# A change to a kernel

A Trainium2 kernel in Tile for eight cores. Each change is traced through the code before it is run; then its result is given, and at the end why.

## The inputs

From the reference program:

~~~python
kernel_name = 'mk_sandwich_d1_jaxref_r8_2f93e9'
_drawn_inputs = setup_float32
def setup_float32(seed: int=0):
    np.random.seed(seed)
    _w = jnp.asarray
    def _L0_attn_setup():
        import math
        import jax, jax.numpy as jnp
        import numpy as np
        N_HEAD = 16
        key = jax.random.key(0)
        k1, k2, k3, k4 = jax.random.split(key, 4)
        B, T, C, R = (4, 256, 128, 64)
        std = 0.02
        return {'hidden_states': jax.random.normal(k1, (B, T, C), dtype=jnp.float32), 'W_basis': jax.random.normal(k2, (R, C), dtype=jnp.float32) * std, 'W_v': jax.random.normal(k3, (C, C), dtype=jnp.float32) * std, 'b_v': jnp.zeros((C,), dtype=jnp.float32), 'W_o': jax.random.normal(k4, (C, C), dtype=jnp.float32) * std, 'b_o': jnp.zeros((C,), dtype=jnp.float32)}
    _L0_attn_in = _L0_attn_setup()
    def _L0_ffn_setup():
        import jax, jax.numpy as jnp
        import numpy as np
        D_IN, D_HID = (128, 512)
        def _ternary(key, shape):
            return jax.random.randint(key, shape, -1, 2).astype(jnp.float32)
        def _tlin(x, w, s):
            return jnp.einsum('bsi,oi->bso', x, w) * s
        key = jax.random.key(0)
        ks = jax.random.split(key, 12)
        inv = lambda fan: 1.0 / np.sqrt(fan).astype(np.float32)
        return {'x': jax.random.normal(ks[0], (4, 256, D_IN), dtype=jnp.float32), 'w1_w': _ternary(ks[1], (D_HID, D_IN)), 'w1_s': jax.random.uniform(ks[2], (D_HID,), dtype=jnp.float32) * inv(D_IN), 'w2_w': _ternary(ks[3], (D_HID, D_IN)), 'w2_s': jax.random.uniform(ks[4], (D_HID,), dtype=jnp.float32) * inv(D_IN), 'h1_w': _ternary(ks[5], (D_HID, D_HID)), 'h1_s': jax.random.uniform(ks[6], (D_HID,), dtype=jnp.float32) * inv(D_HID), 'h2_w': _ternary(ks[7], (D_HID, D_HID)), 'h2_s': jax.random.uniform(ks[8], (D_HID,), dtype=jnp.float32) * inv(D_HID), 'w3_w': _ternary(ks[9], (D_IN, D_HID)), 'w3_s': jax.random.uniform(ks[10], (D_IN,), dtype=jnp.float32) * inv(D_HID)}
    _L0_ffn_in = _L0_ffn_setup()
    _d = {'L0_attn_hidden_states': _L0_attn_in['hidden_states'], 'L0_attn_W_basis': _L0_attn_in['W_basis'], 'L0_attn_W_v': _L0_attn_in['W_v'], 'L0_attn_b_v': _L0_attn_in['b_v'], 'L0_attn_W_o': _L0_attn_in['W_o'], 'L0_attn_b_o': _L0_attn_in['b_o'], 'L0_ffn_w1_w': _L0_ffn_in['w1_w'], 'L0_ffn_w1_s': _L0_ffn_in['w1_s'], 'L0_ffn_w2_w': _L0_ffn_in['w2_w'], 'L0_ffn_w2_s': _L0_ffn_in['w2_s'], 'L0_ffn_h1_w': _L0_ffn_in['h1_w'], 'L0_ffn_h1_s': _L0_ffn_in['h1_s'], 'L0_ffn_h2_w': _L0_ffn_in['h2_w'], 'L0_ffn_h2_s': _L0_ffn_in['h2_s'], 'L0_ffn_w3_w': _L0_ffn_in['w3_w'], 'L0_ffn_w3_s': _L0_ffn_in['w3_s']}
    _x0 = _d['L0_attn_hidden_states']
    _d['L0_attn_hidden_states'] = jax.random.normal(jax.random.fold_in(jax.random.key(0), 1), (8, 1024, 128), dtype=_x0.dtype)
    del _x0
    return _d
def setup_float32(seed=0):
    import zlib
    import numpy as np
    out = dict(_drawn_inputs(seed))
    spreads = {'L0_attn_b_v': (0.0, 0.1), 'L0_attn_b_o': (0.0, 0.1)}
    factors = {}
    for name, (base, spread) in spreads.items():
        noise = np.random.default_rng([zlib.crc32(name.encode()), seed]).standard_normal(out[name].shape)
        drawn = base * np.exp(spread * noise) if base else spread * noise
        out[name] = jnp.asarray(drawn.astype(out[name].dtype))
    for name, factor in factors.items():
        out[name] = (out[name] * factor).astype(out[name].dtype)
    return out
def setup_inputs():
    return {k: jnp.asarray(v).astype(jnp.bfloat16) for k, v in setup_float32(0).items()}
~~~

## The kernel

This version passes the check below.

~~~python
import math
from contextlib import ExitStack
import concourse.bass as bass
import concourse.tile as tile
from concourse import mybir
from concourse.libnrt import PhysicalAddress, get_dma_mask_from_physical, logical_to_physical_core_id
BF = mybir.dt.bfloat16
F32 = mybir.dt.float32
I32 = mybir.dt.int32
ACT = mybir.ActivationFunctionType
ALU = mybir.AluOpType
AX = mybir.AxisListType
ENG = mybir.EngineType
EPS = 1e-5
NEG = -1e30
BASIS_SAFE = 4.0
PIECES = [(0, 2), (2, 4), (4, 6), (6, 7), (7, 8)]
def input_shard_spec():
    rank = ("core_a", "core_b", "hbm")
    spec = {"L0_attn_hidden_states": (rank, None, None)}
    for nm in ("h1", "h2"):
        spec[f"L0_ffn_{nm}_w"] = (rank[1:], rank[0])
        spec[f"L0_ffn_{nm}_s"] = (rank[1:],)
    for nm in ("w1", "w2"):
        spec[f"L0_ffn_{nm}_w"] = (rank[1:], None)
        spec[f"L0_ffn_{nm}_s"] = (rank[1:],)
    return spec
def kernel(tc, ins, outs):
    nc = tc.nc
    x = ins["L0_attn_hidden_states"]
    out = outs[0]
    w = {k[3:]: v for k, v in ins.items()}
    with ExitStack() as es:
        const = es.enter_context(tc.tile_pool(name="const", bufs=1))
        work = es.enter_context(tc.tile_pool(name="work", bufs=4))
        small = es.enter_context(tc.tile_pool(name="small", bufs=8))
        psp = es.enter_context(tc.tile_pool(name="psp", bufs=8, space=bass.MemoryType.PSUM))
        dram = es.enter_context(tc.tile_pool(name="dram", bufs=1, space=bass.MemoryType.DRAM))
        es.enter_context(tc.manual_schedule(engines={ENG.PE, ENG.Activation, ENG.DVE, ENG.Pool, ENG.SP}))
        act, dve = nc.scalar.copy, nc.vector.tensor_copy
        def bank(nm, shape, dt=F32):
            return psp.tile(shape, dt, name=nm, tag="ps")
        x_sb = const.tile([128, 8, 128], BF, name="x_sb")
        xv = x[0].rearrange("(t p) c -> p t c", p=128)
        wb = const.tile([64, 128], BF, name="wb")
        wo = const.tile([128, 128], BF, name="wo")
        wv = const.tile([128, 128], BF, name="wv")
        hn = const.tile([128, 2, 256], BF, name="hn")
        wn = const.tile([128, 2, 128], BF, name="wn")
        w3n = const.tile([128, 512], BF, name="w3n")
        scl = const.tile([128, 4], BF, name="scl")
        vec = {}
        def load_vec(nm):
            vb = const.tile([128, 1], BF, name="vb_" + nm)
            nc.sync.dma_start(out=vb[:], in_=w[nm][:].rearrange("(p t) -> p t", t=1))
            vec[nm] = vb
        nc.scalar.preload_act_table_set("natural_log_exp_and_others")
        nc.sync.dma_start(out=x_sb[:, 0:2, :], in_=xv[:, 0:2, :])
        nc.sync.dma_start(out=x_sb[:, 2:4, :], in_=xv[:, 2:4, :])
        nc.sync.dma_start(out=wb[:], in_=w["attn_W_basis"][:, :])
        nc.sync.dma_start(out=wv[:], in_=w["attn_W_v"][:, :])
        nc.sync.dma_start(out=wo[:], in_=w["attn_W_o"][:, :])
        nc.sync.dma_start(out=x_sb[:, 4:8, :], in_=xv[:, 4:8, :])
        for i, nm in enumerate(("ffn_h1", "ffn_h2", "ffn_w1", "ffn_w2")):
            nc.sync.dma_start(out=scl[:, i:i + 1], in_=w[nm + "_s"][:].rearrange("(p t) -> p t", t=1))
        load_vec("attn_b_v")
        load_vec("attn_b_o")
        for i, nm in enumerate(("ffn_h1", "ffn_h2", "ffn_w1", "ffn_w2")):
            nc.sync.dma_start(out=hn[:, i, :] if i < 2 else wn[:, i - 2, :], in_=w[nm + "_w"][:, :])
        load_vec("ffn_w3_s")
        nc.sync.dma_start(out=w3n[:], in_=w["ffn_w3_w"][:, :])
        mine = const.tile([128, 640], BF, name="mine")
        wall = const.tile([128, 8, 640], BF, name="wall")
        half = nc.scalar.partition_id() // 4
        recvs = [const.tile([64 * (b - a), 8, 256], BF, name=f"recv{a}") for a, b in PIECES]
        cc = es.enter_context(tc.collective(replica_groups=[list(range(8))], shared_outs=[wall[:]] + [r[:] for r in recvs], sems=1 + len(PIECES)))
        warm = const.tile([128, 512], BF, name="warm")
        nc.vector.memset(warm[:], 0.0)
        ones = const.tile([128, 128], BF, name="ones")
        nc.vector.memset(ones[:], 1.0)
        neg = const.tile([128, 128], BF, name="neg")
        nc.vector.memset(neg[:], -1.0 / 128)
        epst = const.tile([128, 1], F32, name="epst")
        nc.vector.memset(epst[:], EPS)
        mhalf = const.tile([128, 2], F32, name="mhalf")
        nc.vector.memset(mhalf[:], -0.5)
        onef = const.tile([128, 1], F32, name="onef")
        nc.vector.memset(onef[:], 1.0)
        ident = const.tile([128, 128], BF, name="ident")
        nc.gpsimd.affine_select(out=ident[:], in_=ones[:], pattern=[[-1, 128]], compare_op=ALU.is_equal,
                                fill=0.0, base=0, channel_multiplier=1)
        cent = const.tile([128, 128], BF, name="cent")
        nc.gpsimd.affine_select(out=cent[:], in_=neg[:], pattern=[[-1, 128]], compare_op=ALU.not_equal,
                                fill=1.0 - 1.0 / 128, base=0, channel_multiplier=1)
        LT = const.tile([65, 1024], BF, name="LT")
        nc.gpsimd.memset(LT[64:65, 0:512], 1.0)
        nc.gpsimd.memset(LT[64:65, 512:1024], 0.0)
        LK = const.tile([65, 512], BF, name="LK")
        nc.gpsimd.memset(LK[64:65, :], 1.0)
        last = const.tile([128, 65], BF, name="last")
        nc.gpsimd.memset(last[:, 0:64], 0.0)
        nc.gpsimd.memset(last[:, 64:65], 1.0)
        va = const.tile([128, 8, 130], BF, name="va")
        nc.gpsimd.memset(va[:, :, 128:129], 1.0)
        def keep_warm(n, cols=512):
            wps = bank("warmps", [128, 512])
            for _ in range(n):
                nc.tensor.matmul(wps[:, 0:cols], lhsT=warm[:, 0:128], rhs=warm[:, 0:cols], start=True, stop=True)
        keep_warm(6)
        xT = const.tile([128, 1024], BF, name="xT")
        mv0 = const.tile([128, 8, 2], F32, name="mv0")
        rs0 = const.tile([128, 8], F32, name="rs0")
        lvw = const.tile([128, 192], BF, name="lvw")
        dg = const.tile([128, 8, 128], BF, name="dg")
        def x_stats(t0, t1):
            sts = []
            for t in range(t0, t1):
                st = small.tile([128, 6], F32, name="st0")
                nc.vector.bn_stats(out=st[:], in_=x_sb[:, t, :])
                sts.append(st)
            for t in range(t0, t1):
                nc.vector.bn_aggr(out=mv0[:, t, :], in_=sts[t - t0][:])
        def x_rstd(t0, t1):
            d = rs0[:, t0:t1]
            nc.scalar.activation(out=d, in_=mv0[:, t0:t1, 1], func=ACT.Ln, bias=epst[:])
            nc.scalar.activation(out=d, in_=d, func=ACT.Exp, scale=-0.5)
        def x_diag(t0, t1):
            for t in range(t0, t1):
                nc.vector.tensor_scalar(out=dg[:, t, :], in0=ident[:], scalar1=rs0[:, t:t + 1], scalar2=None, op0=ALU.mult)
        def x_cols_mm(t0, t1, ps=None):
            ps = ps or bank("xps", [128, 512])
            for t in range(t0, t1):
                u = t % 2
                nc.tensor.matmul(ps[:, u * 128:(u + 1) * 128], lhsT=x_sb[:, t, :], rhs=dg[:, t, :], start=True, stop=True)
            return ps
        def x_cols_copy(ps, t0, t1, eng):
            eng(xT[:, t0 * 128:t1 * 128], ps[:, 0:(t1 - t0) * 128])
        def latent(t0, t1, src=None):
            ps = bank("lps", [64, 512])
            n = (t1 - t0) * 128
            nc.tensor.matmul(ps[:, 0:n], lhsT=lvw[:, 0:64], rhs=xT[:, t0 * 128:t1 * 128] if src is None else src, start=True, stop=True)
            nc.scalar.copy(LT[0:64, t0 * 128:t1 * 128], ps[:, 0:n])
        vps = [None, None]
        vbias = const.tile([128, 128], F32, name="vbias")
        def values_bias():
            for b, rhs in (("v", woT), ("o", cent)):
                nc.tensor.matmul(wbps[:, 256:384], lhsT=vec["attn_b_" + b][:].to_broadcast([128, 128]), rhs=rhs[:], start=b == "v", stop=b == "o")
            nc.vector.tensor_copy(vbias[:], wbps[:, 256:384])
        def values_mm(c):
            for u in range(4):
                t = c * 4 + u
                nc.tensor.matmul(vps[c][:, u, :], lhsT=xT[:, t * 128:(t + 1) * 128], rhs=lvw[:, 64:192], start=True, stop=True)
        aps = bank("aps", [128, 512])
        wbps = bank("wbps", [128, 512])
        woT = const.tile([128, 128], BF, name="woT")
        wbT = const.tile([128, 64], BF, name="wbT")
        junk = const.tile([128, 128], BF, name="junk")
        nm = const.tile([128, 1], F32, name="negm")
        wvc = const.tile([128, 128], BF, name="wvc")
        gram = const.tile([64, 1], F32, name="gram")
        okm = const.tile([1, 1], I32, name="okm")
        def basis_gram():
            nc.tensor.matmul(wbps[0:64, 128:192], lhsT=lvw[:, 0:64], rhs=lvw[:, 0:64], start=True, stop=True)
            nc.scalar.activation(out=junk[0:64, 0:64], in_=wbps[0:64, 128:192], func=ACT.Square, accum_out=gram[:])
        def check_basis():
            nc.tensor.matmul(wbps[0:1, 192:193], lhsT=gram[:], rhs=onef[0:64, :], start=True, stop=True)
            nc.vector.tensor_scalar(out=okm[:], in0=wbps[0:1, 192:193], scalar1=BASIS_SAFE, scalar2=None, op0=ALU.is_le)
        xr = const.tile([128, 8, 128], BF, name="xr")
        xc = const.tile([128, 8, 128], BF, name="xc")
        xrc = const.tile([128, 8, 128], BF, name="xrc")
        xh = const.tile([128, 8, 128], BF, name="xh")
        dsc = const.tile([128, 4, 128], BF, name="dsc")
        def mu_of(c):
            return mv0[:, c * 4:c * 4 + 4, 0].unsqueeze(2).to_broadcast([128, 4, 128])
        def centred_rows(c):
            q = slice(c * 4, c * 4 + 4)
            nc.gpsimd.tensor_tensor(out=xc[:, q, :], in0=x_sb[:, q, :], in1=mu_of(c), op=ALU.subtract)
        def scale_diag():
            nc.gpsimd.tensor_tensor(out=dsc[:], in0=ident[:].unsqueeze(1).to_broadcast([128, 4, 128]),
                                    in1=scl[:].unsqueeze(2).to_broadcast([128, 4, 128]), op=ALU.mult)
        x_stats(0, 2)
        x_rstd(0, 2)
        nc.tensor.matmul(wbps[:, 0:64], lhsT=wb[:], rhs=ident[0:64, 0:64], start=True, stop=True)
        x_stats(2, 4)
        centred_rows(0)
        nc.scalar.activation(out=junk[:], in_=wv[:], func=ACT.Copy, scale=-1.0 / 128, accum_out=nm[:])
        nc.vector.tensor_copy(wbT[:], wbps[:, 0:64])
        x_rstd(2, 4)
        x_diag(0, 2)
        keep_warm(4, 128)
        nc.tensor.matmul(wbps[:, 64:128], lhsT=cent[:], rhs=wbT[:], start=True, stop=True)
        x_cols_copy(x_cols_mm(0, 2), 0, 2, act)
        nc.vector.tensor_copy(lvw[:, 0:64], wbps[:, 64:128])
        x_diag(2, 4)
        nc.scalar.activation(out=wvc[:], in_=wv[:], func=ACT.Identity, bias=nm[:])
        nc.tensor.matmul(aps[:, 0:128], lhsT=wo[:], rhs=cent[:], start=True, stop=True)
        keep_warm(3, 128)
        basis_gram()
        latent(0, 2)
        x_cols_copy(x_cols_mm(2, 4), 2, 4, act)
        x_stats(4, 8)
        nc.scalar.copy(woT[:], aps[:, 0:128])
        check_basis()
        keep_warm(4, 128)
        x_rstd(4, 8)
        x_diag(4, 8)
        latent(2, 4)
        scale_diag()
        nc.tensor.matmul(aps[:, 128:256], lhsT=wvc[:], rhs=woT[:], start=True, stop=True)
        nc.scalar.copy(lvw[:, 64:192], aps[:, 128:256])
        def values(t0, t1):
            u = t0 % 4
            nc.vector.tensor_tensor(out=va[:, t0:t1, 0:128], in0=vps[t0 // 4][:, u:u + t1 - t0, :],
                                    in1=vbias[:].unsqueeze(1).to_broadcast([128, t1 - t0, 128]), op=ALU.add)
        dw3 = const.tile([128, 128], BF, name="dw3")
        w3T = const.tile([128, 4, 128], BF, name="w3T")
        def share_banks():
            return bank("wt", [128, 512]), bank("wtw", [128, 256])
        def share_mm(ps, pw):
            for i in range(2):
                for k in range(2):
                    nc.tensor.matmul(ps[:, (i * 2 + k) * 128:(i * 2 + k + 1) * 128], lhsT=hn[:, i, k * 128:(k + 1) * 128], rhs=dsc[:, i, :],
                                     start=True, stop=True)
            for i in range(2):
                nc.tensor.matmul(pw[:, i * 128:(i + 1) * 128], lhsT=wn[:, i, :], rhs=dsc[:, 2 + i, :], start=True, stop=True)
        def latent_keys(c):
            nc.gpsimd.tensor_copy(LK[0:64, c:c + 256], LT[0:64, 512 + c:768 + c])
        def share_weights(pw):
            nc.scalar.copy(mine[:, 512:640], pw[:, bass.ds(half * 128, 128)])
            cc.remote_dma_broadcast_einops(wall[:], mine[:], remote_sem=cc.sems[0], repeat="R p f -> S p R f")
            cc.wait_inc(cc.sems[0], 16, acquire=[wall[:]])
        def hcols(layer, k, o):
            a = layer * 256 + (k % 2) * 128
            return wall[:, (k // 2) * 4 + o, a:a + 128]
        H1, H2 = 0, 1
        def prep_w3():
            ps = bank("w3p", [128, 4, 128])
            for i in range(4):
                nc.tensor.matmul(ps[:, i, :], lhsT=w3n[:, i * 128:(i + 1) * 128], rhs=dw3[:], start=True, stop=True)
            return ps
        pT = const.tile([128, 36 * 128], BF, name="pT")
        GROUPS = [[(0, 0, 1), (1, 0, 2)], [(2, 0, 3)], [(3, 0, 4)], [(4, 0, 4)], [(5, 0, 4)], [(4, 4, 5), (5, 4, 6)],
                  [(6, 0, 4)], [(7, 0, 4)], [(6, 4, 7)], [(7, 4, 8)]]
        pos = {}
        for grp in GROUPS:
            for j, i0, i1 in grp:
                for i in range(i0, i1):
                    pos[j, i] = len(pos) * 128
        def pblk(j, i, n=1):
            return pT[:, pos[j, i]:pos[j, i] + n * 128]
        xT2 = const.tile([128, 1024], BF, name="xT2")
        sall = const.tile([128, 8], F32, name="sall")
        hh = [const.tile([128, 4, 512], BF, name=f"hh{c}") for c in range(2)]
        ys = [None] * 4
        def lcol(t0, t1):
            return LT[0:64, t0 * 128:t1 * 128]
        def scores(gi):
            sk = bank("sk", [128, 512])
            first = GROUPS[gi][0]
            n = 0
            for j, i0, i1 in GROUPS[gi]:
                for i in range(i0, i1):
                    q, k = lcol(j, j + 1), lcol(i, i + 1)
                    if j >= 4:
                        q = LT[:, j * 128:(j + 1) * 128]
                        k = LT[:, i * 128:(i + 1) * 128] if i < 4 else LK[:, (i - 4) * 128:(i - 3) * 128]
                    nc.tensor.matmul(sk[:, n:n + 128], lhsT=k, rhs=q, start=True, stop=True)
                    n += 128
            nc.scalar.activation(out=pblk(first[0], first[1], n // 128), in_=sk[:, 0:n], func=ACT.Exp, scale=0.125)
        def masks(gi):
            for j, i0, i1 in GROUPS[gi]:
                if i1 == j + 1:
                    nc.gpsimd.affine_select(out=pblk(j, j), in_=pblk(j, j), pattern=[[1, 128]], compare_op=ALU.is_ge, fill=0.0, base=0,
                                            channel_multiplier=-1)
        def safe_scores(j, mq, mk, sq, sk):
            m2 = small.tile([128, 2], F32, name="m2")
            nb = (j + 4) // 4
            for b in range(nb):
                i0, i1 = b * 4, min(j + 1, b * 4 + 4)
                n = (i1 - i0) * 128
                nc.tensor.matmul(sq[:, 0:n], lhsT=lcol(j, j + 1), rhs=lcol(i0, i1), start=True, stop=i1 <= j)
                if i1 == j + 1:
                    nc.tensor.matmul(sq[:, n - 128:n], lhsT=ident[:], rhs=mq[:], start=False, stop=True)
                nc.vector.tensor_reduce(out=m2[:, b:b + 1], in_=sq[:, 0:n], axis=AX.X, op=ALU.max, negate=True)
            if nb == 2:
                nc.vector.tensor_tensor(out=m2[:, 0:1], in0=m2[:, 0:1], in1=m2[:, 1:2], op=ALU.min)
            dm = work.tile([128, 128], BF, name="dm")
            nc.vector.tensor_scalar(out=dm[:], in0=ident[:], scalar1=m2[:, 0:1], scalar2=None, op0=ALU.mult)
            if j >= 4:
                nc.tensor.matmul(sk[0:65, 0:128], lhsT=last[:], rhs=dm[:], start=True, stop=True)
                nc.vector.tensor_copy(LT[64:65, j * 128:(j + 1) * 128], sk[64:65, 0:128])
                return
            for b in range(nb):
                i0, i1 = b * 4, min(j + 1, b * 4 + 4)
                n = (i1 - i0) * 128
                for i in range(i0, i1):
                    sl = sk[:, (i - i0) * 128:(i - i0 + 1) * 128]
                    nc.tensor.matmul(sl, lhsT=lcol(i, i + 1), rhs=lcol(j, j + 1), start=True, stop=False)
                    nc.tensor.matmul(sl, lhsT=ones[:], rhs=dm[:], start=False, stop=i != j)
                    if i == j:
                        nc.tensor.matmul(sl, lhsT=ident[:], rhs=mk[:], start=False, stop=True)
                nc.scalar.activation(out=pblk(j, i0, i1 - i0), in_=sk[:, 0:n], func=ACT.Exp, scale=0.125)
        def attend(pr, lo=0, hi=8):
            if ys[pr] is None:
                ys[pr] = bank("y", [128, 2, 129])
            for u in range(2):
                j = pr * 2 + u
                for i in range(lo, min(j + 1, hi)):
                    nc.tensor.matmul(ys[pr][:, u, :], lhsT=pblk(j, i), rhs=va[:, i, 0:129], start=u == 0 and i == 0, stop=u == 1 and i == j)
        def sums(pr):
            nc.vector.tensor_copy(sall[:, pr * 2:pr * 2 + 2], ys[pr][:, :, 128])
        rsl = [const.tile([128, 2], F32, name=f"rs1{p}") for p in range(4)]
        rsm = [const.tile([128, 2], F32, name=f"rs2{p}") for p in range(4)]
        def pool_rstd(dst, var, eng=None):
            if eng:
                ve = small.tile([128, 2], F32, name="ve")[:, 0:var.shape[-1]]
                eng.tensor_scalar(out=ve, in0=var, scalar1=EPS, scalar2=None, op0=ALU.add)
                var = ve
            nc.gpsimd.tensor_tensor(out=dst, in0=var, in1=mhalf[:, 0:var.shape[-1]], op=ALU.pow)
        def act_rstd(dst, var):
            nc.scalar.activation(out=dst, in_=var, func=ACT.Ln, bias=epst[:])
            nc.scalar.activation(out=dst, in_=dst, func=ACT.Exp, scale=-0.5)
        def norm1(pr):
            mv = small.tile([128, 2, 2], F32, name="mv1")
            s = sall[:, pr * 2:pr * 2 + 2]
            s2 = small.tile([128, 2], F32, name="s2")
            sts = []
            for u in range(2):
                st = small.tile([128, 6], F32, name="st1")
                nc.vector.bn_stats(out=st[:], in_=ys[pr][:, u, 0:128])
                sts.append(st)
            nc.vector.scalar_tensor_tensor(out=s2[:], in0=s, scalar=EPS, in1=s, op0=ALU.mult, op1=ALU.mult)
            for u in range(2):
                nc.vector.bn_aggr(out=mv[:, u, :], in_=sts[u][:])
            nc.vector.tensor_tensor(out=s2[:], in0=s2[:], in1=mv[:, :, 1], op=ALU.add)
            pool_rstd(rsl[pr][:], s2[:])
        def add_rows(pr, u):
            t = pr * 2 + u
            nc.vector.scalar_tensor_tensor(out=xrc[:, t, :], in0=ys[pr][:, u, 0:128], scalar=rsl[pr][:, u:u + 1], in1=xc[:, t, :],
                                           op0=ALU.mult, op1=ALU.add)
        def row_stats(pr):
            var = small.tile([128, 2, 2], F32, name="mv2")
            sts = []
            for u in range(2):
                st = small.tile([128, 6], F32, name="st2")
                nc.vector.bn_stats(out=st[:], in_=xrc[:, pr * 2 + u, :])
                sts.append(st)
            return var, sts
        def row_var(var, sts):
            for u in range(2):
                nc.vector.bn_aggr(out=var[:, u, :], in_=sts[u][:])
        def norm2(c):
            a, b = c * 2, c * 2 + 1
            add_rows(a, 0)
            add_rows(a, 1)
            va_ = row_stats(a)
            add_rows(b, 0)
            row_var(*va_)
            add_rows(b, 1)
            pool_rstd(rsm[a][:], va_[0][:, :, 1], nc.vector)
            vb_ = row_stats(b)
            row_var(*vb_)
            if c == 0:
                act_rstd(rsm[b][:], vb_[0][:, :, 1])
            else:
                pool_rstd(rsm[b][:], vb_[0][:, :, 1], nc.vector)
        def normed_rows(pr, eng):
            for u in range(2):
                t = pr * 2 + u
                if eng == "dve":
                    nc.vector.tensor_scalar(out=xh[:, t, :], in0=xrc[:, t, :], scalar1=rsm[pr][:, u:u + 1], scalar2=None, op0=ALU.mult)
                else:
                    nc.gpsimd.tensor_tensor(out=xh[:, t, :], in0=xrc[:, t, :], in1=rsm[pr][:, u:u + 1].to_broadcast([128, 128]), op=ALU.mult)
        def normed_cols(pr, eng):
            tp = bank("tp", [128, 256], BF)
            for u in range(2):
                nc.tensor.transpose(tp[:, u * 128:(u + 1) * 128], xh[:, pr * 2 + u, :], ident[:])
            eng(xT2[:, pr * 256:(pr + 1) * 256], tp[:])
        def residual_rows(c):
            q = slice(c * 4, c * 4 + 4)
            nc.gpsimd.tensor_tensor(out=xr[:, q, :], in0=xrc[:, q, :], in1=mu_of(c), op=ALU.add)
        def glu(c, outs_=range(4)):
            cols = slice(c * 512, (c + 1) * 512)
            gs = []
            for o in outs_:
                p1 = bank("p1", [128, 512])
                nc.tensor.matmul(p1[:], lhsT=wall[:, o, 512:640], rhs=xT2[:, cols], start=True, stop=True)
                g = work.tile([128, 512], BF, name="g")
                nc.scalar.activation(out=g[:], in_=p1[:], func=ACT.Silu)
                p2 = bank("p2", [128, 512])
                nc.tensor.matmul(p2[:], lhsT=wall[:, 4 + o, 512:640], rhs=xT2[:, cols], start=True, stop=True)
                gs.append((c, o, p2, g))
            return gs
        def glu_ahead():
            ps = [(bank("p1", [128, 512]), bank("p2", [128, 512])) for _ in range(2)]
            for h in (slice(0, 256), slice(256, 512)):
                for o, pp in enumerate(ps):
                    for b, p in enumerate(pp):
                        nc.tensor.matmul(p[:, h], lhsT=wall[:, b * 4 + o, 512:640], rhs=xT2[:, h], start=True, stop=True)
            gs = []
            for o, (p1, p2) in enumerate(ps):
                g = work.tile([128, 512], BF, name="g")
                nc.scalar.activation(out=g[:], in_=p1[:], func=ACT.Silu)
                gs.append((0, o, p2, g))
            return gs
        def glu_mul(gs):
            for c, o, p2, g in gs:
                nc.vector.tensor_tensor(out=hh[c][:, o, :], in0=p2[:], in1=g[:], op=ALU.mult)
        def glu_half(s, o):
            p1, p2 = bank("p1", [128, 2, 256]), bank("p2", [128, 2, 256])
            for p, r in ((p1, 0), (p2, 4)):
                for i in range(2):
                    nc.tensor.matmul(p[:, i, :], lhsT=wall[:, r + o + i, 512:640], rhs=xT2[:, 512 + s:768 + s], start=True, stop=True)
            t = work.tile([128, 2, 256], F32, name="th")
            nc.scalar.activation(out=t[:], in_=p1[:], func=ACT.Tanh, scale=0.5)
            g = work.tile([128, 2, 256], F32, name="gm")
            nc.vector.scalar_tensor_tensor(out=g[:], in0=t[:], scalar=1.0, in1=p1[:], op0=ALU.add, op1=ALU.mult)
            if s and not o:
                b = work.tile([128, 2, 256], F32, name="gb")
                nc.scalar.activation(out=b[:], in_=p2[:], func=ACT.Copy, scale=0.5)
                p2 = b
            return s, o, g, p2
        def glu_half_mul(gs):
            s, o, g, b = gs
            dst = hh[1][:, o:o + 2, s:s + 256]
            if s and not o:
                nc.gpsimd.tensor_tensor(out=dst, in0=g[:], in1=b[:], op=ALU.mult)
            else:
                nc.vector.scalar_tensor_tensor(out=dst, in0=g[:], scalar=0.5, in1=b[:], op0=ALU.mult, op1=ALU.mult)
        scores(0)
        masks(0)
        vps[0] = bank("vps", [128, 4, 128])
        values_bias()
        scores(1)
        masks(1)
        scores(2)
        masks(2)
        xps = [bank("xps", [128, 256]) for _ in range(2)]
        for h in range(2):
            x_cols_mm(4 + h * 2, 6 + h * 2, xps[h])
        values_mm(0)
        wps = share_banks()
        flag = nc.values_load(okm[0:1, 0:1], engines=[ENG.PE, ENG.Activation, ENG.DVE, ENG.Pool, ENG.SP], min_val=0, max_val=1)
        with tc.If(flag == 0):
            xs = const.tile([128, 512], BF, name="xs")
            for h in range(2):
                nc.vector.tensor_copy(xs[:, h * 256:h * 256 + 256], xps[h][:])
            latent(4, 8, xs[:])
            mq = const.tile([128, 128], BF, name="mq")
            nc.gpsimd.memset(mq[:], 0.0)
            mk = const.tile([128, 128], BF, name="mk")
            nc.gpsimd.affine_select(out=mk[:], in_=mq[:], pattern=[[1, 128]], compare_op=ALU.is_ge,
                                    fill=NEG, base=0, channel_multiplier=-1)
            nc.gpsimd.affine_select(out=mq[:], in_=mq[:], pattern=[[-1, 128]], compare_op=ALU.is_ge,
                                    fill=NEG, base=0, channel_multiplier=1)
            sq, sk = bank("sq", [128, 512]), bank("sks", [128, 512])
            for j in range(8):
                safe_scores(j, mq, mk, sq, sk)
        x_cols_copy(xps[0], 4, 6, dve)
        x_cols_copy(xps[1], 6, 8, act)
        latent(4, 6)
        nc.gpsimd.tensor_tensor(out=dw3[:], in0=cent[:], in1=vec["ffn_w3_s"][:].to_broadcast([128, 128]), op=ALU.mult)
        latent_keys(0)
        values(0, 2)
        attend(0)
        values(2, 4)
        share_mm(*wps)
        nc.scalar.copy(mine[:, 0:512], wps[0][:])
        sums(0)
        norm1(0)
        attend(1)
        share_weights(wps[1])
        scores(3)
        sums(1)
        norm1(1)
        latent(6, 8)
        latent_keys(256)
        scores(4)
        vps[1] = bank("vps", [128, 4, 128])
        values_mm(1)
        scores(5)
        scores(6)
        scores(7)
        scores(8)
        norm2(0)
        scores(9)
        masks(5)
        masks(8)
        masks(9)
        nc.scalar.preload_act_table_set("silu_and_others")
        normed_rows(0, "dve")
        normed_rows(1, "dve")
        attend(2, 0, 4)
        attend(3, 0, 4)
        w3ps = prep_w3()
        normed_cols(0, dve)
        keep_warm(1)
        normed_cols(1, dve)
        values(4, 6)
        values(6, 8)
        dve(w3T[:], w3ps[:])
        centred_rows(1)
        residual_rows(0)
        o_sb = const.tile([128, 8, 128], BF, name="o_sb")
        a1 = [const.tile([128, 4, 512], BF, name=f"a1{c}") for c in range(2)]
        a2 = [const.tile([128, 4, 512], BF, name=f"a2{c}") for c in range(2)]
        def hidden_mm(src, wT, order, c0, n):
            ps = {}
            for o, k in order:
                if o not in ps:
                    ps[o] = bank("p", [128, 512])
                nc.tensor.matmul(ps[o][:, 0:n], lhsT=hcols(wT, k, o), rhs=src[:, k, c0:c0 + n], start=k == 0, stop=k == 3)
            return ps
        def hidden_act(ps, dst, c0, n, halves=False):
            for o, p in ps.items():
                d = dst[:, o, c0:c0 + n]
                if halves:
                    d = d.rearrange("p (u q) -> p q u", u=2)
                nc.scalar.activation(out=d, in_=p[:, 0:n], func=ACT.Gelu)
        def by_out(*outs_):
            return [(o, k) for o in outs_ for k in range(4)]
        def by_in(outs_, ks=range(4)):
            return [(o, k) for k in ks for o in outs_]
        def hidden(src, wT, dst, c0, n):
            for o in range(4):
                hidden_act(hidden_mm(src, wT, by_out(o), c0, n), dst, c0, n, True)
        xr2 = const.tile([128, 8, 128], BF, name="xr2")
        def regroup(t0, t1):
            rows = dram.tile([(t1 - t0) * 128, 128], BF, name=f"rows{t0}")
            nc.sync.dma_start(out=rows[:, :].rearrange("(t p) c -> p t c", p=128), in_=xr[:, t0:t1, :])
            nc.sync.dma_start(out=xr2[:, t0:t1, :], in_=rows[:, :].rearrange("(p u) c -> p u c", p=128))
        def regroup_halves():
            for u in range(2):
                nc.sync.dma_start(out=xr2[u * 64:u * 64 + 64, 6:8, :], in_=xr[u::2, 6:8, :])
        def project(t0, t1, piece):
            z = bank("z", [128, 2, 129])
            p0, p1 = piece
            n = p1 - p0
            if n == 1:
                nc.vector.memset(z[:, 0, 128:129], math.sqrt(128.0 * EPS))
            c = p0 // 4
            a = (p0 % 4) * 128
            for i, t in enumerate(range(t0, t1)):
                for k in range(4):
                    nc.tensor.matmul(z[:, i, 0:128], lhsT=a2[c][:, k, a:a + n * 128][:, t - p0::n], rhs=w3T[:, k, :], start=k == 0, stop=k == 3)
            return z, t0, t1, small.tile([128, 2], F32, name="rs3")
        def stats3(*zs):
            for z, t0, t1, rs in zs:
                n = t1 - t0
                mv = small.tile([128, 2, 2], F32, name="mv3")
                sts = []
                for i in range(n):
                    st = small.tile([128, 6], F32, name="st3")
                    nc.vector.bn_stats(out=st[:], in_=z[:, i, 0:128])
                    sts.append(st)
                for i in range(n):
                    nc.vector.bn_aggr(out=mv[:, i, :], in_=sts[i][:])
                pool_rstd(rs[:, 0:n], mv[:, 0:n, 1], nc.vector)
        def square3(zr):
            z, t0, t1, rs = zr
            sq = work.tile([128, 129], BF, name="sq3")
            var = small.tile([128, 1], F32, name="var3")
            nc.scalar.activation(out=sq[:], in_=z[:, 0, :], func=ACT.Square, scale=1.0 / math.sqrt(128.0), accum_out=var[:])
            pool_rstd(rs[:, 0:1], var[:])
        def rows3(zr):
            z, t0, t1, rs = zr
            for i, t in enumerate(range(t0, t1)):
                nc.vector.scalar_tensor_tensor(out=o_sb[:, t, :], in0=z[:, i, 0:128], scalar=rs[:, i:i + 1], in1=xr2[:, t, :], op0=ALU.mult, op1=ALU.add)
        def masks_to_root():
            tot = 0
            root = logical_to_physical_core_id(0, 0)
            for r in range(1, 8):
                tot += bin(get_dma_mask_from_physical(logical_to_physical_core_id(r, 0), root)).count("1")
            return tot
        arrivals = masks_to_root()
        def rows_of(a):
            return a.rearrange("(p u) c -> p u c", p=128)
        def send(*pieces):
            for arm in tc.SwitchCoreId([ENG.Pool], n=128):
                rank = arm.logical % 8
                if rank:
                    phys = logical_to_physical_core_id(arm.logical - rank, 0)
                    pa = PhysicalAddress.from_phys(phys)
                    for pi in pieces:
                        t0, t1 = PIECES[pi]
                        for u in range(1 if t1 - t0 > 1 else 2):
                            h = slice(0, 128) if t1 - t0 > 1 else slice(u * 64, u * 64 + 64)
                            dst = recvs[pi][:, rank, :].rearrange("p (u c) -> p u c", c=128)
                            cc.remote_dma(dst[:, u:u + t1 - t0, :], o_sb[h, t0:t1, :], remote_sem=cc.sems[1 + pi], pid=pa.pnc, routing_id=pa.rid,
                                          dma_engine_mask=get_dma_mask_from_physical(arm.pa.phys, phys))
        def store_own(pi, eng):
            t0, t1 = PIECES[pi]
            dst = out[0][t0 * 128:t1 * 128, :]
            if t1 - t0 > 1:
                for h in (slice(0, 64), slice(64, 128)) if pi < 2 else (slice(0, 128),):
                    eng.dma_start(out=rows_of(dst)[h], in_=o_sb[h, t0:t1, :])
            else:
                eng.dma_start(out=dst.rearrange("(q u) c -> u q c", u=2), in_=o_sb[:, t0, :])
        def store_others(pi):
            t0, t1 = PIECES[pi]
            cc.wait_inc(cc.sems[1 + pi], arrivals * (3 - t1 + t0), acquire=[recvs[pi][:]])
            for r0, r1 in ((1, 5), (5, 8)) if pi < 2 else ((1, 8),):
                nc.sync.dma_start(out=out[r0:r1, t0 * 128:t1 * 128, :].rearrange("r (p u) c -> p r (u c)", u=2), in_=recvs[pi][:, r0:r1, :])
        def collect(*pieces):
            for arm in tc.SwitchCoreId([ENG.Pool, ENG.SP], n=128):
                if arm.logical % 8 == 0:
                    if 0 in pieces:
                        cc.wait_entry_barrier(synchronizes=[r[:] for r in recvs])
                    for pi in pieces:
                        store_others(pi)
        regroup(0, 2)
        regroup(2, 4)
        gs = glu_ahead()
        attend(2, 4)
        gs += glu(0, (2,))
        attend(3, 4)
        glu_mul(gs + glu(0, (3,)))
        nc.scalar.preload_act_table_set("gelu_and_others")
        for pr in (2, 3):
            sums(pr)
            norm1(pr)
        norm2(1)
        hidden_act(hidden_mm(hh[0], H1, by_in((0, 1), (0, 1)) + by_in((2, 3), (0, 1)) + [(o, k) for o in range(4) for k in (2, 3)], 0, 512),
                   a1[0], 0, 512)
        hidden_act(hidden_mm(a1[0], H2, by_in(range(4)), 0, 256), a2[0], 0, 256)
        def h2b(o):
            hidden_act(hidden_mm(a1[0], H2, by_out(o), 256, 256), a2[0], 256, 256)
        normed_rows(2, "dve")
        normed_cols(2, dve)
        h2b(0)
        normed_rows(3, "dve")
        normed_cols(3, dve)
        c0 = glu_half(0, 0)
        residual_rows(1)
        regroup(4, 6)
        regroup_halves()
        h2b(1)
        glu_half_mul(c0)
        c1 = glu_half(0, 2)
        h2b(2)
        glu_half_mul(c1)
        z0 = project(0, 2, (0, 2))
        d0 = glu_half(256, 0)
        h2b(3)
        glu_half_mul(d0)
        stats3(z0)
        d1 = glu_half(256, 2)
        rows3(z0)
        store_own(0, nc.sync)
        send(0)
        collect(0)
        glu_half_mul(d1)
        ps = hidden_mm(hh[1], H1, by_in(range(4)), 0, 256)
        z2 = project(2, 4, (2, 4))
        hidden_act(ps, a1[1], 0, 256)
        stats3(z2)
        rows3(z2)
        store_own(1, nc.sync)
        send(1)
        collect(1)
        hidden_act(hidden_mm(a1[1], H2, by_in(range(4)), 0, 256), a2[1], 0, 256)
        for o in range(2):
            hidden_act(hidden_mm(hh[1], H1, by_out(o), 256, 256), a1[1], 256, 256)
        z4 = project(4, 6, (4, 6))
        stats3(z4)
        rows3(z4)
        store_own(2, nc.sync)
        send(2)
        collect(2)
        for o in range(2, 4):
            hidden_act(hidden_mm(hh[1], H1, by_out(o), 256, 256), a1[1], 256, 256)
        hidden_act(hidden_mm(a1[1], H2, by_in(range(4)), 256, 128), a2[1], 256, 128, True)
        hidden(a1[1], H2, a2[1], 384, 128)
        z6 = project(6, 7, (6, 7))
        z7 = project(7, 8, (7, 8))
        square3(z6)
        square3(z7)
        rows3(z6)
        store_own(3, nc.scalar)
        rows3(z7)
        store_own(4, nc.scalar)
        send(3, 4)
        collect(3, 4)
~~~

## The check

Each version is built for the chip and then run in the instruction-level simulator with its race detector on. The run must end, and the outputs must be finite and agree with the reference within bounds. A version can fail by a data race, a semaphore race, a deadlock, NaN or inf, wrong values, a read of memory that it has not written, or a refusal by the build. The simulator fills memory that was never written with NaN and refuses most reads of bytes that still belong to an earlier tile. Tile gives a tile its slot at its first write; tiles of one tag take their slots in the order in which the code first writes them, while other ready work may be reordered; a deadlock over slots is found when the kernel is built.

## Change 1, to the kernel above

~~~diff
--- before.py
+++ after.py
@@ -357,13 +357,15 @@
             add_rows(b, 0)
             row_var(*va_)
             add_rows(b, 1)
-            pool_rstd(rsm[a][:], va_[0][:, :, 1], nc.vector)
+            if c == 0:
+                act_rstd(rsm[a][:], va_[0][:, :, 1])
+            else:
+                pool_rstd(rsm[a][:], va_[0][:, :, 1], nc.vector)
             vb_ = row_stats(b)
+            if c == 0:
+                normed_rows(0, "dve")
             row_var(*vb_)
-            if c == 0:
-                act_rstd(rsm[b][:], vb_[0][:, :, 1])
-            else:
-                pool_rstd(rsm[b][:], vb_[0][:, :, 1], nc.vector)
+            pool_rstd(rsm[b][:], vb_[0][:, :, 1], nc.vector)
         def normed_rows(pr, eng):
             for u in range(2):
                 t = pr * 2 + u
@@ -394,6 +396,11 @@
         def glu_ahead():
             ps = [(bank("p1", [128, 512]), bank("p2", [128, 512])) for _ in range(2)]
             for h in (slice(0, 256), slice(256, 512)):
+                if h.start:
+                    attend(2, 4)
+                    normed_cols(1, dve)
+                    values(6, 8)
+                    dve(w3T[:], w3ps[:])
                 for o, pp in enumerate(ps):
                     for b, p in enumerate(pp):
                         nc.tensor.matmul(p[:, h], lhsT=wall[:, b * 4 + o, 512:640], rhs=xT2[:, h], start=True, stop=True)
@@ -480,25 +487,20 @@
         values_mm(1)
         scores(5)
         scores(6)
+        norm2(0)
         scores(7)
         scores(8)
-        norm2(0)
         scores(9)
         masks(5)
         masks(8)
         masks(9)
         nc.scalar.preload_act_table_set("silu_and_others")
-        normed_rows(0, "dve")
-        normed_rows(1, "dve")
         attend(2, 0, 4)
-        attend(3, 0, 4)
         w3ps = prep_w3()
         normed_cols(0, dve)
-        keep_warm(1)
-        normed_cols(1, dve)
+        attend(3, 0, 4)
         values(4, 6)
-        values(6, 8)
-        dve(w3T[:], w3ps[:])
+        normed_rows(1, "dve")
         centred_rows(1)
         residual_rows(0)
         o_sb = const.tile([128, 8, 128], BF, name="o_sb")
@@ -611,7 +613,6 @@
         regroup(0, 2)
         regroup(2, 4)
         gs = glu_ahead()
-        attend(2, 4)
         gs += glu(0, (2,))
         attend(3, 4)
         glu_mul(gs + glu(0, (3,)))
@@ -626,15 +627,15 @@
         def h2b(o):
             hidden_act(hidden_mm(a1[0], H2, by_out(o), 256, 256), a2[0], 256, 256)
         normed_rows(2, "dve")
-        normed_cols(2, dve)
         h2b(0)
         normed_rows(3, "dve")
+        normed_cols(2, dve)
+        h2b(1)
         normed_cols(3, dve)
         c0 = glu_half(0, 0)
         residual_rows(1)
         regroup(4, 6)
         regroup_halves()
-        h2b(1)
         glu_half_mul(c0)
         c1 = glu_half(0, 2)
         h2b(2)
~~~

### Trace

1. The diff, hunk by hunk.
 - `norm2`: for `c == 0`, `rsm[0]` now comes from `act_rstd` and `rsm[1]` from `pool_rstd`; `normed_rows(0, "dve")` is called between `row_stats(b)` and `row_var`. Touches `rsm`, `xh` rows 0 and 1, small tag `ve`.
 - `glu_ahead`: between its two column halves come `attend(2, 4)`, `normed_cols(1, dve)`, `values(6, 8)` and `dve(w3T[:], w3ps[:])`. Touches `ys[2]`, a new `tp` of PSUM tag `ps`, `vps[1]`, `w3ps`.
 - Mid section: `norm2(0)` moves before `scores(7)`; `normed_rows(0)`, `keep_warm(1)`, `normed_cols(1)`, `values(6, 8)` and the `w3T` copy leave; `attend(3, 0, 4)` moves after `normed_cols(0)`; `normed_rows(1)` moves after `values(4, 6)`.
 - Call site: `attend(2, 4)` after `glu_ahead()` is removed.
 - Tail: `normed_cols(2)` moves behind `normed_rows(3)`, and `h2b(1)` moves before `normed_cols(3)`.

2. `norm2(0)`. Does `normed_rows(0, "dve")` read `rsm[0]` before it is written? `act_rstd(rsm[a][:], va_[0][:, :, 1])` is issued first, after `row_var(*va_)` has filled both `u` columns. The Ln writes `[128, 2]`, the Exp rewrites it, and Tile adds the wait on the DVE side. `normed_rows` is defined below `norm2` but is only looked up at the call, after both definitions. `xrc` rows 0 and 1 come from `add_rows(0, 0)` and `add_rows(0, 1)`. `pool_rstd(rsm[1])` reads `var` after `row_var(*vb_)`, adds EPS on DVE, then raises to -0.5 on Pool; all its operands are in SBUF, so Pool touches no PSUM. The arithmetic equals the Ln and Exp form. This hunk holds.

3. Activation tables. Ln and Exp in `act_rstd` now come before `scores(7)`, ahead of `preload_act_table_set("silu_and_others")`, so the set holding exp and ln is still active. The Trainium skill says a function absent from the active set gives garbage without a fault; none is absent here.

4. `norm2(0)` before `scores(7)`. It reads `ys[0]` and `ys[1]`, finished by `attend(0)` and `attend(1)`; `rsl[0]` and `rsl[1]`, set by `norm1(0)` and `norm1(1)`; and `xc[:, 0:4]` from `centred_rows(0)`. The `scores` banks are written by PE and read by Activation. Activation waits in `act_rstd` for DVE statistics, and that DVE work waits for nothing from `scores(7)` or later. No cycle.

5. Data order for the first half of `glu_ahead`. The slice 0 to 256 of `xT2` is written by `normed_cols(0, dve)`, from `xh` rows 0 and 1. The slice 256 to 512 is written by `normed_cols(1, dve)`, from rows 2 and 3, which `normed_rows(1, "dve")` writes earlier. The second half's matmuls are issued after that copy, so the values are present under the right names. `w3ps` is bound before `glu_ahead()` is called.

6. PSUM slots of tag `ps`. The pool has `bufs=8`, and each tile takes one 2 KiB bank, `tp` included since PSUM tiles are padded to a bank. The live set on entry to `glu_ahead` is:
 - `ys[2]`: written by `attend(2, 0, 4)`, still to be accumulated by `attend(2, 4)` and read in `sums(2)`, `norm1(2)` and `norm2(1)`. Live.
 - `ys[3]`: written by `attend(3, 0, 4)`, still to be read in the same later lines. Live.
 - `w3ps`: written by `prep_w3()`; its reader `dve(w3T[:], w3ps[:])` is now inside `glu_ahead`. Live.
 - `vps[1]`: written by `values_mm(1)`; `values(4, 6)` reads two of its four blocks, and `values(6, 8)` is now inside `glu_ahead`. Live.
 - `ys[0]` and `ys[1]`: last read by `add_rows` in `norm2(0)`. Free.
 - The `tp` of `normed_cols(0)`: its DVE copy precedes. Free. The `sk` banks are freed by their Exps.
 That makes 4 live.

7. First half of `glu_ahead`, `h = 0:256`. For `o = 0` the matmuls first write `p1` and `p2`, live 5 and 6; for `o = 1` they write the second pair, live 7 and 8. Can any of the four be released before the second half? Each is written again at `p[:, 256:512]`, and the Silu and `glu_mul` come after that. So all eight banks are held.

8. Second trip, `h.start == 256`. `attend(2, 4)` writes the existing `ys[2]` and takes no bank. Then `normed_cols(1, dve)` runs `tp = bank("tp", [128, 256], BF)`, and its first `nc.tensor.transpose` is the first write: a ninth tile for eight slots. Which release could serve it? Only four kinds of tile hold slots:
 - the `p1`/`p2` tiles, whose next accessors are PE matmuls behind this transpose;
 - `ys[2]` and `ys[3]`, whose readers `sums` and `norm1` are far later, and `attend(3, 4)` on PE is also behind;
 - `vps[1]`, released by `values(6, 8)` on DVE;
 - `w3ps`, released by the `w3T` copy on DVE.

9. Can DVE reach those last two? Inside `normed_cols` the line `eng(xT2[:, pr * 256:(pr + 1) * 256], tp[:])` with `eng = dve` is issued before `values(6, 8)` and the `w3T` copy. It reads `tp`, so it waits for the transposes. The kernel sets `tc.manual_schedule(engines={ENG.PE, ENG.Activation, ENG.DVE, ENG.Pool, ENG.SP})`, so the written order of DVE is its queue order, and the Trainium skill describes the VectorE queue as strict FIFO. The PE transpose waits for a bank; the bank waits for `values(6, 8)` or the `w3T` copy; both stand behind the DVE copy that waits for the transpose. The cycle is closed.

10. Does the count agree with the kernel before the change? There `values(6, 8)` and the `w3T` copy precede `glu_ahead`, so its live set is `ys[2]`, `ys[3]` and four tiles, 6; `glu(0, (2,))` makes exactly 8. Then the Silus free three `p1` banks before `glu(0, (3,))`. So eight fits there, and the two tiles held longer here plus `tp` make nine.

11. Tail hunk. `normed_cols(2)` after `normed_rows(3)` reads `xh` rows 4 and 5, already written; `h2b(1)` reads `a1[0]` columns 256 to 512, complete. Only `tp` and single `p` banks are live there, well under eight. Nothing more is found.

12. Weighing. The data order, tables and arithmetic hold. The slot cycle in `glu_ahead` does not depend on timing: with PE and DVE in written order it is met on every schedule, and a cycle over slots is found when the kernel is built. The only softening would be a scheduler that moved `values(6, 8)` ahead of the `tp` copy, against the manual schedule. The forecast is a deadlock at the first transpose of `normed_cols(1)`.

Verdict before the run: it deadlocks (chance of passing: 5 in 100).

### Result

The version deadlocked.

~~~text
concourse.bass_interp.DeadlockException: Deadlock detected!
Tile tp_657 (needed by I-658, InstMatmult from kernel.py::379) is waiting for a slot of tag 'ps' of pool 'psp' (bufs=8); all of that tag's slots are held by p1_646, p1_648, p2_647, p2_649, vps_539, w3p_611, y_602, y_620.
If the tiles on a line above must be live at the same time, raise bufs= for their tag or give some of them another tag.
Core 0, ins I-659, InstMatmult from kernel.py::379 deadlocked waiting for instruction I-658, InstMatmult from kernel.py::379 to start in instruction I-659
Core 0, ins I-660, InstTensorCopy from kernel.py::380 deadlocked waiting for instruction I-659, InstMatmult from kernel.py::379 to complete in instruction I-660
Core 0, ins I-660, InstTensorCopy from kernel.py::380 deadlocked waiting for instruction I-658, InstMatmult from kernel.py::379 to complete in instruction I-660
Core 0, ins I-661, InstTensorTensor from kernel.py::213 deadlocked waiting for instruction I-660, InstTensorCopy from kernel.py::380 to start in instruction I-661
Core 0, ins I-662, InstTensorCopy from kernel.py::403 deadlocked waiting for instruction I-661, InstTensorTensor from kernel.py::213 to start in instruction I-662
Core 0, ins I-663, InstMatmult from kernel.py::406 deadlocked waiting for instruction I-660, InstTensorCopy from kernel.py::380 to complete in instruction I-663
Core 0, ins I-663, InstMatmult from kernel.py::406 deadlocked waiting for instruction I-659, InstMatmult from kernel.py::379 to start in instruction I-663
Core 0, ins I-664, InstMatmult from kernel.py::406 deadlocked waiting for instruction I-660, InstTensorCopy from kernel.py::380 to complete in instruction I-664
Core 0, ins I-664, InstMatmult from kernel.py::406 deadlocked waiting for instruction I-663, InstMatmult from kernel.py::406 to start in instruction I-664
Core 0, ins I-665, InstMatmult from kernel.py::406 deadlocked waiting for instruction I-660, InstTensorCopy from /o
~~~

## Trying a fix

Steps 8 and 9 found this: tp_657, needed by I-658, is the ninth tile. I-661 (values(6, 8)) and I-662 (the w3T copy) would free vps_539 and w3p_611, but are queued behind I-660, the tp copy. Both releases must precede that copy.

~~~diff
--- before.py
+++ after.py
@@ -399,7 +399,7 @@
                 if h.start:
                     attend(2, 4)
-                    normed_cols(1, dve)
                     values(6, 8)
                     dve(w3T[:], w3ps[:])
+                    normed_cols(1, dve)
                 for o, pp in enumerate(ps):
                     for b, p in enumerate(pp):
~~~

Both releasing instructions read banks that PE filled before `glu_ahead`, so neither waits for the transpose. With their two slots free, six tiles stay live and `tp` makes seven. After its copy, `glu(0, (2,))` reaches eight, and the Silus free banks for `glu(0, (3,))`. The second-half matmuls still follow the `xT2` copy. The remaining risk is a fault in the tail that the deadlock hid; the operands and bank counts there look sound. Chance of passing: 90 in 100.

The patched version passed the check.

The run confirms that the patch cures the fault for the check; the patched version was not run on a chip, and no run tested a hunk alone. "Both releases must precede that copy" is false: `values(6, 8)` alone would admit `tp`. For `glu(0, (2,))`, "reaches eight" holds only as a ceiling. The patch makes the `xT2` copy wait behind two DVE instructions. Moving both before `glu_ahead()` would also serve.

## Why change 1 failed

The deciding rule comes from the code and the message: under `manual_schedule` DVE keeps its written order, and a tile waits for its slot at its first write. Before the change, `normed_cols(1, dve)`, `values(6, 8)` and the `w3T` copy all preceded `glu_ahead()`. No `p1` or `p2` held a bank across that `tp`, and the reads that free `vps[1]` and `w3ps` waited for no matmul of `glu_ahead`.

On a chip. The build stops while the instructions are being ordered, so no program exists and nothing reaches a chip.

The trace in hindsight. The forecast of a deadlock was right, for the right cause. Steps 6 to 9 decided it, and they hold.

Step 11 is false: "Only `tp` and single `p` banks are live there, well under eight". The `by_in(range(4))` call before `h2b(0)` leaves four `p` banks awaiting Gelu, so with two `h2b` banks and two `tp` up to eight can be held. Those Gelus wait only for earlier matmuls, so no cycle follows; the patched version keeps this tail and passed.

Step 10 is false in "makes exactly 8": eight is the ceiling. Once the two earlier Silus have run, the count is 6.

Step 12 is false in "The only softening": a scheduler that moved the `w3T` copy ahead of the `tp` copy would free a bank as well.

The deadlock did not test steps 2 and 3. The patched version keeps the lines that they trace, and its pass agrees with both steps.

To carry over. When a change allocates a tile while others of its tag stay open, count every holder of that tag at the new tile's first write. If they fill the slots, at least one of them must be able to finish its last use without waiting for that write. A last use that stands behind the new tile's writer or reader on an engine kept in written order cannot.
